# A change to a kernel

A Trainium2 kernel in raw Bass. Each change is traced through the code before it is run; then its result is given, and at the end why.

## The inputs

From the reference program:

~~~python
kernel_name = 'mk_xattn_ffn_d1_seqx_r4_0f6130'
~~~

The reference program's inputs, by name, type and shape:

~~~text
x: float32 [64, 128, 256]
ctx_768: float32 [64, 128, 192]
mask_BxS2_bk0: bool [64, 128]
L0_xattn_ln_x_g: float32 [192]
L0_xattn_ln_x_b: float32 [192]
L0_xattn_ln_l_g: float32 [256]
L0_xattn_ln_l_b: float32 [256]
L0_xattn_qn_g: float32 [64]
L0_xattn_kn_g: float32 [64]
L0_xattn_Wq: float32 [256, 256]
L0_xattn_Wkv: float32 [512, 192]
L0_xattn_Wlkv: float32 [512, 256]
L0_xattn_Wo: float32 [256, 256]
L0_xattn_bo: float32 [256]
L0_ffn_router_weight: float32 [32, 256]
L0_ffn_router_bias: float32 [32]
L0_ffn_gate_w: float32 [32, 128, 256]
L0_ffn_up_w: float32 [32, 128, 256]
L0_ffn_down_w: float32 [32, 256, 128]
L0_ffn_shared_gate_w: float32 [256, 256]
L0_ffn_shared_up_w: float32 [256, 256]
L0_ffn_shared_down_w: float32 [256, 256]
~~~

## The kernel

This version passes the check below. Parts that the changes do not touch are left out, as marked.

~~~python
import concourse.bass as bass
from concourse import mybir
from contextlib import ExitStack
P = 128
NB, D, DC = 64, 256, 192
H, DH = 4, 64
E, I, TOPK, NG = 32, 128, 4, 4
UNITS = NB // 2
T = NB * P
ROW = D + 2
TILES = (T * TOPK + E * (P - 1)) // P
SLOTS = 8
# ... lines 13 to 16 left out
LN_EPS, RMS_EPS = 1e-5, 1e-8
SCALE, ROUTE_SCALE = DH ** -0.5, 2.5
NEG = 1e30
BIG = 3e38
NOWHERE = T * TOPK + 7
class Unit:
    def __init__(self, i, par):
        self.i, self.par = i, par
        self.n = 2 * i + par
    def __add__(self, d):
        q, r = divmod(self.par + d, 2)
        return Unit(self.i + q, r)
    def exists(self):
        return 0 <= self.n < UNITS
def ge(eng, sem, value):
    if value > 0:
        eng.wait_ge(sem, value)
def upto(value, cap):
    return min(value, cap)
def at(start, n):
    return slice(start, start + n) if isinstance(start, int) else bass.ds(start, n)
def in_order(step, n):
    for s in range(n):
        step(Unit(s // 2, s % 2))
# ... lines 41 to 52 stand in the diff
          rw, rb, gate, up, down, sgate, sup, sdown, out):
    fp32, bf16, i32, u8 = mybir.dt.float32, mybir.dt.bfloat16, mybir.dt.int32, mybir.dt.uint8
# ... lines 55 to 57 left out
    with ExitStack() as c:
        def sb(name, shape, dt=fp32):
            return c.enter_context(nc.sbuf_tensor(name, shape, dt))
        def pb(name, shape):
            return c.enter_context(nc.psum_tensor(name, shape, fp32))
        def sem(name):
            return c.enter_context(nc.semaphore(name))
# ... lines 65 to 107 left out
        wj = part(2, TOPK, E)
        pay_last = part(2, TOPK, ROW)
        early = E - -(-late // D)
# ... lines 111 to 117 stand in the diff
        tri = sb("tri", [P, P], bf16)
# ... lines 119 to 121 left out
        bo_b = sb("bo_b", [P, D])
# ... lines 123 to 132 stand in the diff
        sc = sb("sc", [P, 2, E])
# ... lines 134 to 143 left out
        wts = sb("wts", [P, 2, E])
        wsum = sb("wsum", [P, 2])
        before = sb("before", [P, 2, E], bf16)
# ... lines 147 to 156 left out
        history = sb("history", [P, UNITS, E])
# ... lines 158 to 164 stand in the diff
        page_e = sb("page_e", [P, NPT])
        page_i = sb("page_i", [P, NPT], i32)
        tab_pc = sb("tab_pc", [P, NPT], i32)
# ... lines 168 to 176 left out
        consts = sem("consts")
# ... lines 178 to 181 left out
        mask_ready = sem("mask_ready")
        hats, xhat = sem("hats"), sem("xhat")
        t_x, t_c, t_k, t_q, t_n = sem("t_x"), sem("t_c"), sem("t_k"), sem("t_q"), sem("t_n")
        e_x, e_c, e_k, e_q, e_n = sem("e_x"), sem("e_c"), sem("e_k"), sem("e_q"), sem("e_n")
        pa_full, pb_full, pc_full = sem("pa_full"), sem("pb_full"), sem("pc_full")
        pa_free, pb_free, pc_free = sem("pa_free"), sem("pb_free"), sem("pc_free")
        sq_full, ss_done, scaled = sem("sq_full"), sem("ss_done"), [sem("scaled0"), sem("scaled1")]
        s_full, m_done, exp_done = sem("s_full"), sem("m_done"), sem("exp_done")
        pt_full, pt_ev = sem("pt_full"), sem("pt_ev")
        pv_full, on_done, ot_full, ot_ev = sem("pv_full"), sem("on_done"), sem("ot_full"), sem("ot_ev")
        y_full, y_done = sem("y_full"), sem("y_done")
        pay_x, lg_full, lg_exp = sem("pay_x"), sem("lg_full"), sem("lg_exp")
        ch_done, pos_full = sem("ch_done"), sem("pos_full")
# ... lines 195 to 202 stand in the diff
        table_made = sem("table_made")
# ... lines 204 to 230 left out
        block = c.enter_context(nc.Block())
# ... lines 232 to 238 stand in the diff
            return pay_mid if u.n % 3 == 1 else pay[:, 0:2] if u.n % 3 == 0 else pay[:, 2:4]
        def slots(u):
            return slot[:, 3 if u.n == UNITS - 1 else u.n % 3]
# ... lines 242 to 247 left out
        def rsqrt(link, y, v, g, t):
# ... lines 249 to 277 left out
        @block.sync
# ... lines 279 to 290 stand in the diff
                (w_lat[:, :, 0:D], wq.rearrange("(k p) n -> p k n", p=P)),
# ... lines 292 to 302 left out
            ):
                sp.dma_start(dst, src).then_inc(consts, 16)
            load(Unit(0, 1))
            for dst, src in ((w_sg, sgate), (w_su, sup), (w_sd, sdown)):
                sp.dma_start(dst[:, :, :], src.rearrange("(k p) n -> p k n", p=P)).then_inc(shared_in, 16)
# ... lines 308 to 314 left out
            def step(s):
# ... lines 316 to 319 left out
            sp.wait_ge(made, MADE)
# ... lines 321 to 323 left out
            sp.wait_ge(y_done, NB)
            for k in range(2):
                for which, w in ((0, gate), (1, up)):
                    sp.dma_start(w_gu[:, :, k, which * I:(which + 1) * I], w[:, k]).then_inc(weights_e, 16)
            sp.wait_ge(sx_done, 2 * IN_ARENA)
            sp.dma_start(w_dn[:, 0:early], down[:, 0:early]).then_inc(weights_e, 16)
            for b in range(3):
                sp.wait_ge(scat[b], scattered(b, UNITS))
            for par in range(2):
                sp.wait_ge(blank[par], BLANK_UNIT * UNITS // 2)
            sp.wait_ge(rows_ready, UNITS)
            def load_tile(t, n):
                ge(sp, xst_full, t - SLOTS + 1)
                ge(sp, dest_kept, t - SLOTS + 1)
                sp.dma_start(xs[n], lists[at(t * P, P), :]).then_inc(xs_in[n], 16)
# ... lines 339 to 342 left out
            for n in range(SLOTS):
                sp.wait_ge(y_out[n], 16 * (TILES // SLOTS))
            sp.wait_ge(dn_full, TILES)
            er_d = expert_out.rearrange("(b p k) n -> p b k n", p=P, k=TOPK)
            out_d = out.rearrange("b p n -> p b n")
            def load_er(v):
                ge(sp, dC, v - ER_DEPTH + 1)
                sp.dma_start(er[:, v % ER_DEPTH], er_d[:, at(2 * v, 2)]).then_inc(er_in[v % ER_DEPTH], 16)
            def store(v):
                sp.wait_ge(res_done, v + 1)
                sp.dma_start(out_d[:, at(2 * v, 2), :], res[:, v % 2]).then_inc(stored[v % 2], 16)
# ... lines 354 to 359 left out
            for m in stored:
                sp.wait_ge(m, 16 * UNITS // 2)
        @block.gpsimd
        def _(pool):
            pool.memset(ident[:, :], 0.0).then_inc(q3, 1)
            pool.memset(tri[:, :], 0.0).then_inc(q3, 1)
# ... lines 366 to 368 left out
            pool.memset(va[:, :], 1.0).then_inc(made, 1)
            pool.memset(mask_row[:, :, :, :, :], 0.0).then_inc(q3, 1)
# ... lines 371 to 375 left out
            pool.memset(pad[:, :, D + 1:ROW].bitcast(i32), NOWHERE).then_inc(made, 1)
# ... lines 377 to 381 left out
            pool.iota(place[:, :, :], pattern=[[P * TOPK, 2], [1, TOPK]], base=0,
                      channel_multiplier=TOPK).then_inc(made, 1)
            pool.wait_ge(q3, 3)
# ... lines 385 to 388 left out
            pool.wait_ge(made, MADE)
# ... lines 390 to 420 stand in the diff
                ge(pool, blank[u.par], BLANK_UNIT * (u.i + 1))
                paced = (u + 4).exists()
# ... lines 423 to 457 stand in the diff
                pool.indirect_dma_start(
                    expert_out, bass.IndirectOffsetOnAxis(ap=dest[:, t % DESTS, 1:2], axis=0),
                    yy[n], None, bounds_check=T * TOPK - 1, oob_is_err=False).then_inc(y_out[n], 16)
# ... lines 461 to 463 left out
        def _(pe):
            pe.wait_ge(consts, 16 * CONSTS)
            pe.wait_ge(made, MADE)
            def turn_inputs(u):
                pe.wait_ge(xhat, u.n + 1)
# ... lines 469 to 474 left out
                pe.wait_ge(hats, u.n + 1)
# ... lines 476 to 478 left out
                    m = pe.transpose(ps[1][0:KC, D + j * P:D + (j + 1) * P], c_hat[:, j, P:DC], ident[:, :])
# ... lines 480 to 487 stand in the diff
                        m = pe.transpose(ps[0][:, k * D + j * P:k * D + (j + 1) * P],
                                         paid(u)[:, j, 0, k * P:(k + 1) * P], ident[:, :])
                m.then_inc(t_n, 1)
            def project_q(u, j):
                b = 2 * u.n + j
                pe.wait_ge(e_x, u.n + 1)
# ... lines 494 to 499 left out
                m.then_inc(pa_full, 1)
            def project_kv(u, j):
# ... lines 502 to 508 left out
                pe.matmul(ps[3][:, :], cT[0:KC, 1, tok], w_ctx[0:KC, 1, :], start=False, stop=True)\
                  .then_inc(pb_full, 1)
            def project_v(u, j):
                b = 2 * u.n + j
                pe.wait_ge(e_x, u.n + 1)
# ... lines 514 to 520 left out
                m.then_inc(pc_full, 1)
            def turn_k(u, j):
                bank = ps[1 - j]
                pe.wait_ge(scaled[j], u.n + 1)
                if j == 0:
# ... lines 526 to 532 stand in the diff
                m.then_inc(t_k, 1)
            def turn_q(u):
                pe.wait_ge(e_k, 2 * u.n + 1)
# ... lines 536 to 540 left out
            def scores(u, j):
                b = 2 * u.n + j
                pe.wait_ge(mask_ready, u.n + 1)
                pe.wait_ge(e_q, u.n + 1)
                pe.wait_ge(e_k, b + 1)
# ... lines 546 to 553 left out
                m.then_inc(s_full, 1)
            def turn_probs(u, j):
                b = 2 * u.n + j
                pe.wait_ge(exp_done, b + 1)
                for key in range(2):
                    for g in range(H):
                        m = pe.transpose(psS[:, key].rearrange("p a n -> p (a n)")[:, g * P:(g + 1) * P],
                                         probs[:, j, g, key * P:(key + 1) * P], ident[:, :])
                m.then_inc(pt_full, 1)
            def mix_values(u, j):
# ... lines 564 to 573 left out
                m.then_inc(pv_full, 1)
            def turn_o(u, j):
                b = 2 * u.n + j
                pe.wait_ge(on_done, b + 1)
                for k in range(2):
                    m = pe.transpose(psO[:, k * P:(k + 1) * P], o_n[:, k * P:(k + 1) * P], ident[:, :])
                m.then_inc(ot_full, 1)
            def out_proj(u, j):
                b = 2 * u.n + j
                pe.wait_ge(ot_ev, b + 1)
                pe.wait_ge(pb_free, upto(2 * u.n + 4, NB))
                for k in range(2):
                    m = pe.matmul(ps[2 + j][:, 0:D], oT[:, k * P:(k + 1) * P], w_o[:, k, :], start=k == 0, stop=k == 1)
                m.then_inc(y_full, 1)
            def logits(u):
                pe.wait_ge(e_n, u.n + 1)
                ge(pe, ranks_read, u.n)
                pe.wait_ge(pc_free, upto(2 * u.n + 6, NB))
                for j in range(2):
                    for k in range(2):
                        m = pe.matmul(ps[4][:, D + j * E:D + (j + 1) * E], n1T[:, k, j * P:(j + 1) * P], w_r[:, k, :],
                                      start=k == 0, stop=k == 1)
                m.then_inc(lg_full, 1)
            def positions(u):
                pe.wait_ge(ch_done, u.n + 1)
                pe.wait_ge(lg_exp, upto(u.n + 1, UNITS))
                pe.wait_ge(pc_free, upto(2 * u.n + 8, NB))
# ... lines 601 to 606 left out
                    pe.matmul(o, ones_sq[:, :], before[:, u.par, :], start=False, stop=True)
# ... lines 608 to 653 stand in the diff
            for j in range(2):
                project_q(Unit(0, 0), j)
                project_kv(Unit(0, 0), j)
# ... lines 657 to 663 left out
            def shared_turn(u):
# ... lines 665 to 669 left out
                                         n1_of(u)[:, j, k * P:(k + 1) * P], ident[:, :])
# ... lines 671 to 676 stand in the diff
                        m = pe.matmul(ps[2 + mm][:, which * D:(which + 1) * D], w[:, k, mm * P:(mm + 1) * P],
# ... lines 678 to 687 left out
            def table_as_row():
                pe.wait_ge(table_made, 1)
                for q in range(NPT):
                    m = pe.matmul(ps[4][0:1, q * P:(q + 1) * P], tab_f[:, q:q + 1], ident[:, :], start=True, stop=True)
# ... lines 692 to 719 stand in the diff
# ... lines 720 to 773 left out
        def _(act):
            act.wait_ge(made, MADE)
            def normalise_x(u):
                act.wait_ge(dN, N_LINKS * (u.n + 1))
# ... lines 778 to 781 left out
                a.then_inc(xhat, 1)
            def normalise_c(u):
                ge(act, t_c, u.n)
                for j in range(2):
                    a = act.activation(c_hat[:, j, :], c_in[:, u.par, j, :],
                                       ACT.Identity, bias=nb[:, 2 + j:3 + j], scale=ra[:, 2 + j:3 + j])
# ... lines 788 to 794 stand in the diff
                               ACT.Identity, bias=nb[:, 4 + j:5 + j], scale=ra[:, 4 + j:5 + j]).then_inc(pay_x, 1)
            def inputs(u):
# ... lines 797 to 801 left out
                a.then_inc(e_x, 1)
# ... lines 803 to 806 left out
            def projected_q(u, j):
                b = 2 * u.n + j
                act.wait_ge(pa_full, b + 1)
                ge(act, ss_done, b - 1)
                act.activation(sq[:, j, 0:2 * D], ps[2][:, :], ACT.Square)
                ge(act, t_q, u.n)
                act.activation(raw[:, j, 0:2 * D], ps[2][:, :], ACT.Copy).then_inc(pa_free, 1)
            def projected_kv(u, j):
                b = 2 * u.n + j
                act.wait_ge(pb_full, b + 1)
                act.activation(sq[:, j, 2 * D:3 * D], ps[3][:, 0:D], ACT.Square).then_inc(sq_full, 1)
                act.activation(raw[:, j, 2 * D:3 * D], ps[3][:, 0:D], ACT.Copy)
                ge(act, pv_full, 2 * u.n - 3 + j)
                act.activation(vv[:, 4 * u.par + 2 * j, :, 0:DH],
                               ps[3][:, D:2 * D].rearrange("p (h d) -> p h d", d=DH), ACT.Copy).then_inc(pb_free, 1)
            def values_copy(u, j):
                b = 2 * u.n + j
                act.wait_ge(pc_full, b + 1)
                act.activation(vv[:, 4 * u.par + 2 * j + 1, :, 0:DH],
                               ps[4][:, 0:D].rearrange("p (h d) -> p h d", d=DH), ACT.Copy).then_inc(pc_free, 1)
            def exps(u, j):
                b = 2 * u.n + j
                act.wait_ge(m_done, b + 1)
                ge(act, pt_full, b - 1)
                for g in range(H):
                    a = act.activation(probs[:, j, g, :], psS[:, g // 2, g % 2], ACT.Exp,
                                       bias=nmax[:, j, g:g + 1])
                a.then_inc(exp_done, 1)
            def probs_copy(u, j):
                b = 2 * u.n + j
                act.wait_ge(pt_full, b + 1)
                ge(act, pv_full, b - 1)
                for key in range(2):
                    a = act.activation(probsT[:, j, key, :], psS[:, key].rearrange("p a n -> p (a n)"), ACT.Copy)
                a.then_inc(pt_ev, 1)
            def o_copy(u, j):
                b = 2 * u.n + j
                act.wait_ge(ot_full, b + 1)
                ge(act, y_full, b)
                act.activation(oT, psO[:, 0:D], ACT.Copy).then_inc(ot_ev, 1)
            def n1_copy(u):
                act.wait_ge(t_n, u.n + 1)
                ge(act, lg_full, u.n)
                act.activation(n1T.rearrange("p k n -> p (k n)"), ps[0][:, :], ACT.Copy).then_inc(e_n, 1)
            def logit_exp(u):
                act.wait_ge(lg_full, u.n + 1)
                ge(act, ch_done, u.n)
                act.activation(esc[:, :, :].rearrange("p j e -> p (j e)"), ps[4][:, D:D + 2 * E], ACT.Exp,
                               scale=-1.0).then_inc(lg_exp, 1)
            def k_copy(u, j):
                act.wait_ge(t_k, 2 * u.n + j + 1)
                ge(act, s_full, 2 * (u.n - 2) + j + 1)
                act.activation(kT[:, 2 * u.par + j].rearrange("p k n -> p (k n)"), ps[1 - j][:, :], ACT.Copy)\
                   .then_inc(e_k, 1)
            def q_copy(u):
                act.wait_ge(t_q, u.n + 1)
# ... lines 863 to 905 stand in the diff
                    inputs(s + 2)
            normalise_x(Unit(0, 0))
            normalise_c(Unit(0, 0))
            act.wait_ge(consts, 16 * CONSTS)
# ... lines 910 to 933 left out
            def shared_silu(u, mm):
                act.wait_ge(sgu_full, 2 * u + mm + 1)
                ge(act, sd_full, 2 * (u - 1))
                act.activation(gated(u)[:, mm, :], ps[2 + mm][:, 0:D], ACT.Silu).then_inc(ssg_done, 1)
            last = Unit(UNITS // 2 - 1, 1)
            act.wait_ge(scat[1], scattered(1, UNITS - 1))
            norm_again(0)
            turned(0)
            for u in range(EARLY):
                if u + 1 < EARLY:
# ... lines 944 to 962 stand in the diff
            act.wait_ge(weights_e, 16 * 5)
            act.wait_ge(sd_full, 2 * EARLY)
# ... lines 965 to 1005 left out
        def _(dve):
            dve.wait_ge(made, MADE)
            def chain(order, per_unit, u):
                n = [0]
                def link(ins):
                    n[0] += 1
                    ins.then_inc(order, 1)
# ... lines 1013 to 1019 stand in the diff
                    dve.bn_stats(stats[:, j, :], x1[:, at(2 * run.n + j, 1), :].rearrange("p a n -> p (a n)"))
                    m = dve.bn_stats(stats[:, 2 + j, :], c_in[:, run.par, j, :])
                m.then_inc(dI, 1)
            def x1_statistics(run):
# ... lines 1024 to 1030 stand in the diff
                    link(m)
                else:
                    link(dve.bn_stats(stats[:, 4, :], c_in[:, run.par, 0, :]))
# ... lines 1034 to 1037 left out
                link(m)
# ... lines 1039 to 1076 stand in the diff
                ge(dve, exp_done, b - 1)
                dve.tensor_reduce(nmax[:, j, :], psS[:, :, :, :].rearrange("p r k n -> p (r k) n"), AX, ALU.max,
                                  negate=True).then_inc(m_done, 1)
            def normalise_o(u, j):
                b = 2 * u.n + j
                dve.wait_ge(pv_full, b + 1)
                ge(dve, ot_full, b)
                o = psO[:, 0:H * (DH + 1)].rearrange("p (g d) -> p g d", d=DH + 1)
                dve.reciprocal(rden[:, :], o[:, :, DH]).then_inc(dS, 1)
                dve.wait_ge(dS, b + 1)
                dve.tensor_tensor(o_n.rearrange("p (k r d) -> p r k d", k=2, r=2),
                                  o[:, :, 0:DH].rearrange("p (r k) d -> p r k d", k=2),
                                  rden[:, :].rearrange("p (r k o) -> p r k o", k=2, o=1).to_broadcast([P, 2, 2, DH]),
                                  ALU.mult).then_inc(on_done, 1)
            def residual(u, j):
                b = 2 * u.n + j
                dve.wait_ge(y_full, b + 1)
# ... lines 1094 to 1107 stand in the diff
                link(dve.tensor_scalar(esc[:, :, :], esc[:, :, :], 1.0, None, ALU.add))
                link(dve.reciprocal(sc[:, :, :], esc[:, :, :]))
                link(dve.tensor_tensor(sfc[:, :, :], sc[:, :, :], rb_b[:, :, :].to_broadcast([P, 2, E]), ALU.add))
# ... lines 1111 to 1114 left out
            def best_groups(u):
# ... lines 1116 to 1125 left out
            def best_experts(u):
# ... lines 1127 to 1140 left out
            def choose_experts(u):
# ... lines 1142 to 1151 left out
            def read_ranks(u):
                dve.wait_ge(pos_full, u.n + 1)
                rank = ps[4][:, D + 2 * E:D + 4 * E].rearrange("p (j e) -> p j e", j=2)
                both = [P, 2, E]
                dve.tensor_tensor(later[:, :, :], rank, kept[:, :, :].to_broadcast(both), ALU.is_ge)
                dve.scalar_tensor_tensor(code[:, :, :], rank, 1.0, off[:, :, :].to_broadcast(both), ALU.add, ALU.add)
                dve.tensor_scalar(need_i[:, :], ps[4][:, D + 4 * E:D + 5 * E], float(P - 1), None, ALU.add)\
                   .then_inc(ranks_read, 1)
            def assign(u):
                link, n = chain(dR, R_LINKS, u)
# ... lines 1162 to 1168 stand in the diff
                link(dve.tensor_tensor(new[:, :, :], need[:, :, :], kept[:, :, :], ALU.subtract))
# ... lines 1170 to 1175 stand in the diff
                link(dve.scalar_tensor_tensor(moved[:, :, :], new[:, :, :], 0.0, delta[:, :, :], ALU.is_gt, ALU.mult))
                dve.tensor_tensor(code[:, :, :], code[:, :, :], later[:, :, :], ALU.add)
# ... lines 1178 to 1183 left out
                link(m)
# ... lines 1185 to 1231 stand in the diff
            dve.wait_ge(consts, 16 * CONSTS)
            dve.tensor_tensor(gqk[:, 0:1], gqk[:, 1:2], gqk[:, 2:3], ALU.mult).then_inc(gains, 1)
            dve.wait_ge(gains, 1)
            dve.tensor_scalar(gqk[:, 0:1], gqk[:, 0:1], SCALE, None, ALU.mult).then_inc(gains, 1)
            dve.wait_ge(gains, 2)
# ... lines 1237 to 1245 stand in the diff
                g = gated(u)[:, mm, :]
                dve.tensor_tensor(g, g, ps[2 + mm][:, D:2 * D], ALU.mult).then_inc(sh_done, 1)
            dbank = [psS[:, 0].rearrange("p a n -> p (a n)"), psS[:, 1].rearrange("p a n -> p (a n)")]
            def add_shared(u):
                for j in range(2):
                    dve.wait_ge(sd_full, 2 * u + j + 1)
                    xb = x1[:, 2 * u + j, :]
                    dve.tensor_tensor(xb, xb, dbank[j][:, 0:D], ALU.add).then_inc(sx_done, 1)
            def shared_step(u):
                shared_hidden(u, 0)
                shared_hidden(u, 1)
# ... lines 1257 to 1268 stand in the diff
            read_ranks(last + -1)
            assign(last + -1)
            shared_step(2)
            top_scores(last)
            best_groups(last)
# ... lines 1274 to 1280 stand in the diff
                m = dve.tensor_scalar(hist_j[:, :], history[:, :, :].rearrange("p u e -> p (u e)"), first[:, q:q + 1],
                                      0.0, ALU.is_le, ALU.add, accum_out=page_e[:, q:q + 1])
# ... lines 1283 to 1285 left out
            dve.wait_ge(dB, NPT + 1)
# ... lines 1287 to 1293 stand in the diff
            add_shared(EARLY - 1)
# ... lines 1295 to 1305 left out
            def keep_dest(t, n):
                dve.wait_ge(xs_in[n], arrived(t))
                ge(dve, y_out[n], left(t - (DESTS - SLOTS)))
                dve.tensor_copy(dest[:, t % DESTS, :], xs[n][:, D:ROW].bitcast(i32)).then_inc(dest_kept, 1)
# ... lines 1310 to 1318 left out
            def sum_rows(v):
                dve.wait_ge(er_in[v % ER_DEPTH], 16 * (v // ER_DEPTH + 1))
                four = er[:, v % ER_DEPTH]
                dve.tensor_tensor(e2, four[:, :, 0:2, :], four[:, :, 2:4, :], ALU.add).then_inc(dC, 1)
                dve.wait_ge(dC, v + 1)
                dve.tensor_tensor(esum, e2[:, :, 0, :], e2[:, :, 1, :], ALU.add).then_inc(dD, 1)
# ... lines 1325 to 1327 left out
                dve.tensor_tensor(res[:, v % 2], esum, x1[:, at(2 * v, 2), :], ALU.add).then_inc(res_done, 1)
# ... lines 1329 to 1368 left out
~~~

## The check

Each version is built for the chip and then run in the instruction-level simulator with its race detector on. The run must end, and the outputs must be finite and agree with the reference within bounds. A version can fail by a data race, a semaphore race, a deadlock, NaN or inf, wrong values, a read of memory that it has not written, or a refusal by the build. The simulator fills memory that was never written with NaN and refuses most reads of bytes that still belong to an earlier tile.

## Change 1, to the kernel above

~~~diff
--- before.py
+++ after.py
@@ -41,12 +41,11 @@
 RSQRT_STEPS = 8
 N_LINKS = 4 + RSQRT_STEPS
 G_LINKS, C_LINKS, R_LINKS = 8, 13, 23
-K_LINKS = 1 + RSQRT_STEPS
 BLANK_UNIT = 16 * 2 * TOPK // FILL
 CONSTS = 20
 MADE = 17
 DESTS = 16
-EARLY = 9
+EARLY = 7
 IN_ARENA = 4
 ER_DEPTH = 4
 def build(nc, x, ctx, mask, ln_x_g, ln_x_b, ln_l_g, ln_l_b, qn_g, kn_g, wq, wkv, wlkv, wo, bo,
@@ -111,7 +110,7 @@
         w_gu = arena[:, 0:E * 2 * D].rearrange("p (e k n) -> p e k n", e=E, k=2)
         w_dn = arena[:, E * 2 * D:E * 3 * D].rearrange("p (e n) -> p e n", e=E)
         pay = sb("pay", [P, 4, TOPK, ROW])
-        mask_u8 = sb("mask_u8", [1, 2, 2, P], u8)
+        mask_u8 = sb("mask_u8", [1, 4, 2, P], u8)
         mask_row = sb("mask_row", [1, 2, 2, 2, 2 * P], bf16)
         ones_row = sb("ones_row", [1, P], bf16)
         ones_sq = sb("ones_sq", [P, P], bf16)
@@ -123,10 +122,8 @@
         rb_b = sb("rb_b", [P, 1, E])
         stats = sb("stats", [P, 6, 6])
         mv = sb("mv", [P, 6, 2])
-        va, ra, nb = sb("va", [P, 18]), sb("ra", [P, 18]), sb("nb", [P, 6])
-        ss, rq = sb("ss", [P, 12]), sb("rq", [P, 12])
-        ry, rt = sb("ry", [P, 18]), sb("rt", [P, 18])
-        ky = sb("ky", [P, 2, 12])
+        va, ra, nb = sb("va", [P, 30]), sb("ra", [P, 30]), sb("nb", [P, 6])
+        ry, rt = sb("ry", [P, 30]), sb("rt", [P, 30])
         nmax = sb("nmax", [P, 2, H])
         rden = sb("rden", [P, H])
         esc = sb("esc", [P, 2, E])
@@ -158,7 +155,6 @@
         code = sb("code", [P, 2, E])
         code2 = sb("code2", [P, 2, E])
         c8 = sb("c8", [P, 2, 8])
-        w4 = sb("w4", [P, 2, TOPK])
         slot = sb("slot", [P, 4, 2, TOPK], i32)
         place = sb("place", [P, 2, TOPK], i32)
         first = sb("first", [P, NPT])
@@ -195,8 +191,8 @@
         before_done = sem("before_done")
         rows_ready = sem("rows_ready")
         scat = [sem("scat0"), sem("scat1"), sem("scat2")]
-        dI, dK, dN, dR, dS = sem("dI"), sem("dK"), sem("dN"), sem("dR"), sem("dS")
-        q3, weighed = sem("q3"), sem("weighed")
+        dI, dN, dR, dS = sem("dI"), sem("dN"), sem("dR"), sem("dS")
+        q3 = sem("q3")
         placed = sem("placed")
         biased = sem("biased")
         ranks_read = sem("ranks_read")
@@ -232,7 +228,7 @@
         def scaling(j):
             heads = raw[:, j, :].rearrange("p (g d) -> p g d", d=DH)
             return (heads, heads,
-                    (ra[:, 6:18] if j == 0 else rq).rearrange("p (g o) -> p g o", o=1).to_broadcast([P, 12, DH]))
+                    ra[:, 6 + 12 * j:18 + 12 * j].rearrange("p (g o) -> p g o", o=1).to_broadcast([P, 12, DH]))
         def paid(u):
             if u.n == UNITS - 1:
                 return pay_last
@@ -279,12 +275,12 @@
         def _(sp):
             def load(u):
                 ge(sp, hats, u.n - 1)
-                ge(sp, mask_ready, u.n - 1)
+                ge(sp, mask_ready, u.n - 3)
                 sp.dma_start(x1[:, at(2 * u.n, 2), :],
                              x[at(2 * u.n, 2)].rearrange("j p n -> p j n")).then_inc(loaded[u.par], 16)
                 sp.dma_start(c_in[:, u.par], ctx[at(2 * u.n, 2)].rearrange("j p n -> p j n"))\
                   .then_inc(loaded[u.par], 16)
-                sp.dma_start(mask_u8[0:1, u.par], mask[0:1, at(2 * u.n, 2), :])\
+                sp.dma_start(mask_u8[0:1, u.n % 4], mask[0:1, at(2 * u.n, 2), :])\
                   .then_inc(loaded[u.par], 16)
             load(Unit(0, 0))
             for dst, src in (
@@ -390,31 +386,22 @@
             def mask_bias(u):
                 ge(pool, loaded[u.par], 48 * (u.i + 1))
                 ge(pool, s_full, 2 * (u.n - 1))
-                pool.tensor_scalar(mask_row[0:1, u.par, :, 0, 0:P], mask_u8[0:1, u.par], NEG, -NEG,
-                                   ALU.mult, ALU.add)
-                pool.tensor_scalar(mask_row[0:1, u.par, :, 1, 0:P], mask_u8[0:1, u.par], NEG, -NEG,
-                                   ALU.mult, ALU.add).then_inc(mask_ready, 1)
+                pool.tensor_scalar(mask_row[0:1, u.par, :, :, 0:P],
+                                   mask_u8[0:1, u.n % 4].rearrange("o j (k n) -> o j k n", k=1).to_broadcast([1, 2, 2, P]),
+                                   NEG, -NEG, ALU.mult, ALU.add).then_inc(mask_ready, 1)
             def add_bias(u):
-                ge(pool, hats, u.n + 1)
+                ge(pool, xhat, u.n + 1)
+                ge(pool, s_full, 2 * u.n - 1)
                 xu = x1[:, at(2 * u.n, 2), :]
                 pool.tensor_tensor(xu, xu, bo_b[:, :].rearrange("p (o n) -> p o n", o=1).to_broadcast([P, 2, D]),
                                    ALU.add).then_inc(biased, 1)
             def places(u):
                 ge(pool, pay_x, 2 * u.n + 2)
-                ge(pool, placed, 2 * u.n)
-                pool.tensor_copy(paid(u)[:, :, :, D + 1:ROW].bitcast(i32),
-                                 place[:, :, :].rearrange("p j (k o) -> p j k o", o=1)).then_inc(placed, 1)
-                ge(pool, placed, 2 * u.n + 1)
-                pool.tensor_scalar(place[:, :, :], place[:, :, :], float(2 * P * TOPK), None, ALU.add)\
-                    .then_inc(placed, 1)
-            def weights(u):
-                ge(pool, dR, R_LINKS * (u.n + 1))
-                pool.tensor_tensor(paid(u)[:, :, :, D:D + 1],
-                                   w4[:, :, :].rearrange("p j (k o) -> p j k o", o=1),
-                                   wsum[:, :].rearrange("p (j k o) -> p j k o", k=1, o=1).to_broadcast([P, 2, TOPK, 1]),
-                                   ALU.mult).then_inc(weighed, 1)
+                pool.tensor_scalar(paid(u)[:, :, :, D + 1:ROW].bitcast(i32),
+                                   place[:, :, :].rearrange("p j (k o) -> p j k o", o=1),
+                                   float(u.n * 2 * P * TOPK), None, ALU.add).then_inc(placed, 1)
             def scatter(u):
-                ge(pool, weighed, u.n + 1)
+                ge(pool, placed, u.n + 1)
                 ge(pool, rows_ready, u.n + 1)
                 if u.n == 0:
                     pool.wait_ge(blank_start, 16 * E // FILL)
@@ -423,35 +410,32 @@
                 for j in range(2):
                     for k in range(TOPK):
                         if paced and (j, k) == (0, 2):
-                            pool.wait_ge(pa_full, 2 * u.n + 9)
+                            pool.wait_ge(pb_full, 2 * u.n + 10)
                         if paced and (j, k) == (0, 3):
-                            pool.wait_ge(pc_full, 2 * u.n + 9)
+                            pool.wait_ge(s_full, 2 * u.n + 8)
                         if paced and (j, k) == (1, 0):
-                            pool.wait_ge(pt_full, 2 * u.n + 7)
+                            pool.wait_ge(pv_full, 2 * u.n + 7)
                         if paced and (j, k) == (1, 1):
-                            pool.wait_ge(pa_full, 2 * u.n + 10)
+                            pool.wait_ge(pt_full, 2 * u.n + 8)
                         if paced and (j, k) == (1, 2):
-                            pool.wait_ge(s_full, 2 * u.n + 8)
+                            pool.wait_ge(pv_full, 2 * u.n + 8)
                         if paced and (j, k) == (1, 3):
-                            pool.wait_ge(pv_full, 2 * u.n + 7)
+                            pool.wait_ge(y_full, 2 * u.n + 7)
                         pool.indirect_dma_start(
                             lists, bass.IndirectOffsetOnAxis(ap=slots(u)[:, j, k:k + 1], axis=0),
                             paid(u)[:, j, k, :], None).then_inc(scat[u.n % 3], 16)
             def step(s):
-                if (s + 2).exists():
-                    add_bias(s + 2)
-                if (s + -2).exists():
-                    places(s + -2)
-                if (s + 2).exists():
-                    mask_bias(s + 2)
-                if (s + -2).exists():
-                    weights(s + -2)
-                    scatter(s + -2)
+                a, r = s + 1, s + -3
+                if a.exists():
+                    add_bias(a)
+                    mask_bias(a)
+                if r.exists():
+                    places(r)
+                    scatter(r)
             mask_bias(Unit(0, 0))
-            mask_bias(Unit(0, 1))
+            pool.wait_ge(consts, 16 * CONSTS)
             add_bias(Unit(0, 0))
-            add_bias(Unit(0, 1))
-            in_order(step, UNITS + 2)
+            in_order(step, UNITS + 3)
             def scatter_tile(t, n):
                 pool.wait_ge(dest_kept, t + 1)
                 pool.wait_ge(yy_done, t + 1)
@@ -480,8 +464,8 @@
                 m.then_inc(t_c, 1)
             def turn_n1(u):
                 pe.wait_ge(pay_x, 2 * u.n + 2)
-                pe.wait_ge(e_x, upto(u.n + 3, UNITS))
-                pe.wait_ge(e_k, upto(2 * u.n + 4, NB))
+                pe.wait_ge(e_x, upto(u.n + 4, UNITS))
+                pe.wait_ge(e_k, upto(2 * u.n + 6, NB))
                 ge(pe, e_n, u.n)
                 for j in range(2):
                     for k in range(2):
@@ -526,7 +510,7 @@
                     pe.wait_ge(e_c, u.n + 1)
                 else:
                     pe.wait_ge(e_x, u.n + 1)
-                    ge(pe, e_n, u.n - 1)
+                    ge(pe, e_n, u.n - 2)
                 for k in range(2):
                     pe.transpose(bank[:, k * D:k * D + P], raw[:, j, 2 * D + k * P:2 * D + (k + 1) * P], ident[:, :])
                     m = pe.transpose(bank[:, k * D + P:(k + 1) * D], raw[:, j, D + k * P:D + (k + 1) * P], ident[:, :])
@@ -608,46 +592,38 @@
                 pe.matmul(ps[4][:, D + 4 * E:D + 5 * E], ones_sq[:, :], before[:, 1 - u.par, :],
                           start=True, stop=True).then_inc(pos_full, 1)
             def step(s):
-                a, cc, r = s + 1, s + -1, s + -2
-                if s.exists():
-                    scores(s, 0)
+                a, cc, r = s + 1, s + -2, s + -3
+                scores(s, 0)
+                if r.exists():
+                    positions(r)
                 if a.exists():
                     project_q(a, 0)
                     project_kv(a, 0)
-                    project_v(a, 0)
-                if s.exists():
-                    turn_probs(s, 0)
-                if a.exists():
                     project_q(a, 1)
-                if s.exists():
-                    scores(s, 1)
-                if a.exists():
-                    project_kv(a, 1)
-                if s.exists():
-                    mix_values(s, 0)
-                    turn_probs(s, 1)
-                    turn_o(s, 0)
-                if a.exists():
-                    project_v(a, 1)
-                if a.exists():
-                    turn_k(a, 0)
-                if s.exists():
-                    mix_values(s, 1)
-                if r.exists():
-                    positions(r)
+                turn_probs(s, 0)
                 if cc.exists():
                     turn_n1(cc)
-                if s.exists():
-                    out_proj(s, 0)
-                    turn_o(s, 1)
-                if a.exists():
-                    turn_k(a, 1)
+                if a.exists():
+                    project_kv(a, 1)
                 if cc.exists():
                     logits(cc)
+                scores(s, 1)
+                if a.exists():
+                    project_v(a, 0)
+                mix_values(s, 0)
+                turn_probs(s, 1)
+                turn_o(s, 0)
+                if a.exists():
+                    project_v(a, 1)
+                mix_values(s, 1)
+                out_proj(s, 0)
+                if a.exists():
+                    turn_k(a, 0)
+                    turn_k(a, 1)
+                turn_o(s, 1)
                 if a.exists():
                     turn_q(a)
-                if s.exists():
-                    out_proj(s, 1)
+                out_proj(s, 1)
                 if (s + 2).exists():
                     turn_inputs(s + 2)
             turn_inputs(Unit(0, 0))
@@ -671,6 +647,8 @@
                 m.then_inc(nt_full, 1)
             def shared_up(u, mm):
                 pe.wait_ge(nt_ev, u + 1)
+                if u == 0:
+                    pe.wait_ge(y_done, NB - 1 + mm)
                 ge(pe, sh_done, 2 * u - 1 + mm)
                 for which, w in ((0, w_sg), (1, w_su)):
                     for k in range(2):
@@ -692,28 +670,31 @@
                 m.then_inc(table_row, 1)
             last = Unit(UNITS // 2 - 1, 1)
             pe.wait_ge(shared_in, 16 * 3)
-            pe.wait_ge(y_done, NB - 1)
+            positions(last + -2)
             shared_turn(0)
             for u in range(EARLY + 1):
+                if u == 4:
+                    positions(last)
                 if u < EARLY:
                     shared_up(u, 0)
+                if u == 1:
+                    turn_n1(last)
                 if u + 1 < EARLY:
                     shared_turn(u + 1)
                 if u == 0:
-                    pe.wait_ge(y_done, NB)
+                    turn_n1(last + -1)
+                if u == 2:
+                    logits(last)
                 if u < EARLY:
                     shared_up(u, 1)
+                if u == 0:
+                    logits(last + -1)
+                if u == 1:
+                    positions(last + -1)
                 if u == EARLY:
                     table_as_row()
                 if u >= 1:
                     shared_down(u - 1)
-                if u == 1:
-                    turn_n1(last)
-                    positions(last + -1)
-                if u == 2:
-                    logits(last)
-                if u == 4:
-                    positions(last)
             pe.wait_ge(rows_ready, UNITS)
             pe.wait_ge(sh_done, 2 * EARLY)
             pe.wait_ge(sx_done, 2 * EARLY)
@@ -788,7 +769,7 @@
                 a.then_inc(hats, 1)
             def rows_to_scatter(u, j):
                 if j == 0:
-                    act.wait_ge(dN, N_LINKS * (u.n + 4))
+                    act.wait_ge(dN, N_LINKS * (u.n + 5))
                     if u.n != UNITS - 1:
                         ge(act, scat[u.n % 3], scattered(u.n % 3, u.n))
                 act.activation(paid(u)[:, j, :, 0:D], x1[:, at(2 * u.n + j, 1), :].to_broadcast([P, TOPK, D]),
@@ -863,43 +844,40 @@
                 act.activation(qT[:, u.par].rearrange("p k j n -> p (k j n)"), ps[1][:, :], ACT.Copy,
                                scale=gqk[:, 0:1]).then_inc(e_q, 1)
             def step(s):
-                a, cc = s + 1, s + -1
-                if s.exists():
-                    exps(s, 0)
-                if a.exists():
-                    projected_q(a, 0)
-                    projected_kv(a, 0)
-                    values_copy(a, 0)
-                if s.exists():
-                    probs_copy(s, 0)
-                if a.exists():
-                    projected_q(a, 1)
+                a, cc = s + 1, s + -2
                 if cc.exists():
                     rows_to_scatter(cc, 0)
-                if s.exists():
-                    exps(s, 1)
+                exps(s, 0)
+                if a.exists():
+                    projected_q(a, 0)
+                if cc.exists():
+                    rows_to_scatter(cc, 1)
+                if a.exists():
+                    projected_kv(a, 0)
+                    projected_q(a, 1)
+                probs_copy(s, 0)
+                if cc.exists():
+                    n1_copy(cc)
                 if a.exists():
                     projected_kv(a, 1)
+                if cc.exists():
+                    logit_exp(cc)
                 if (s + 2).exists():
                     normalise_x(s + 2)
-                if s.exists():
-                    probs_copy(s, 1)
-                    o_copy(s, 0)
+                    normalise_c(s + 2)
+                if a.exists():
+                    values_copy(a, 0)
+                exps(s, 1)
+                probs_copy(s, 1)
+                o_copy(s, 0)
                 if a.exists():
                     values_copy(a, 1)
                     k_copy(a, 0)
-                if cc.exists():
-                    rows_to_scatter(cc, 1)
-                if (s + 2).exists():
-                    normalise_c(s + 2)
-                if cc.exists():
-                    n1_copy(cc)
-                if s.exists():
-                    o_copy(s, 1)
-                if a.exists():
                     k_copy(a, 1)
-                if cc.exists():
-                    logit_exp(cc)
+                else:
+                    rows_to_scatter(s + -1, 0)
+                    rows_to_scatter(s + -1, 1)
+                o_copy(s, 1)
                 if a.exists():
                     q_copy(a)
                 if (s + 2).exists():
@@ -944,19 +922,22 @@
                     if u + 1 == IN_ARENA:
                         act.wait_ge(scat[2], scattered(2, UNITS))
                     norm_again(u + 1)
+                if u == 0:
+                    n1_copy(last + -1)
                 if u == 1:
                     act.wait_ge(blank_start, 16 * E // FILL)
                     for par in range(2):
                         act.wait_ge(blank[par], BLANK_UNIT * UNITS // 2)
                 shared_silu(u, 0)
+                if u == 1:
+                    n1_copy(last)
                 if u + 1 < EARLY:
                     turned(u + 1)
                 shared_silu(u, 1)
                 if u == 0:
                     rows_to_scatter(last, 0)
                     rows_to_scatter(last, 1)
-                if u == 1:
-                    n1_copy(last)
+                    logit_exp(last + -1)
                 if u == 2:
                     logit_exp(last)
             act.wait_ge(table_in, 1)
@@ -1013,7 +994,7 @@
                     ge(dve, order, per_unit * u.n + n[0])
                 return link, n
             def parts_of(run):
-                return run.exists(), (run + -3).exists()
+                return run.exists(), (run + -4).exists()
             def input_statistics(run):
                 ge(dve, loaded[run.par], 48 * (run.i + 1))
                 for j in range(2):
@@ -1024,7 +1005,7 @@
                 link, n = chain(dN, N_LINKS, run)
                 new, old = parts_of(run)
                 if old:
-                    u = run + -3
+                    u = run + -4
                     ge(dve, y_done, 2 * u.n + 2)
                     for j in range(2):
                         m = dve.bn_stats(stats[:, 4 + j, :], x1[:, at(2 * u.n + j, 1), :].rearrange("p a n -> p (a n)"))
@@ -1039,38 +1020,37 @@
             def square_sums(u, j):
                 b = 2 * u.n + j
                 dve.wait_ge(sq_full, b + 1)
-                dve.tensor_reduce(va[:, 6:18] if j == 0 else ss[:, :],
+                dve.tensor_reduce(va[:, 6 + 12 * j:18 + 12 * j],
                                   sq[:, j, :].rearrange("p (g d) -> p g d", d=DH), AX, ALU.add).then_inc(ss_done, 1)
-                dve.wait_ge(ss_done, b + 1)
             def norms(run):
                 link, n = chain(dN, N_LINKS, run)
                 n[0] = 2
                 new, old = parts_of(run)
-                heads = run + -1
+                heads = run + -2
                 if new:
                     dve.tensor_scalar(va[:, 0:2], mv[:, 0:2, 1], 1.0 + LN_EPS, LN_EPS * LN_EPS, ALU.mult, ALU.add)
                 lo, hi = 2 if new else 4, 6 if old else 4
                 if hi > lo:
                     m = dve.tensor_scalar(va[:, lo:hi], mv[:, lo:hi, 1], LN_EPS, None, ALU.add)
                 if heads.exists():
-                    square_sums(heads, 0)
-                    v = va[:, 6:18]
+                    dve.wait_ge(ss_done, 2 * heads.n + 2)
+                    v = va[:, 6:30]
                     m = dve.tensor_scalar(v, v, 1.0 / DH, RMS_EPS * RMS_EPS, ALU.mult, ALU.max)
                 link(m)
                 lo = 0 if new else 4
-                top = 18 if heads.exists() else hi
+                top = 30 if heads.exists() else hi
                 ge(dve, hats, upto(run.n, UNITS))
-                ge(dve, pay_x, 2 * (run.n - 3))
+                ge(dve, pay_x, 2 * (run.n - 4))
                 rsqrt(link, ra[:, lo:top], va[:, lo:top], ry[:, lo:top], rt[:, lo:top])
                 if old:
-                    u = run + -3
+                    u = run + -4
                     dve.scalar_tensor_tensor(mr[:, at(2 * u.n, 2), 0], mv[:, 4:6, 0], -1.0, ra[:, 4:6], ALU.mult, ALU.mult)
                     dve.tensor_copy(mr[:, at(2 * u.n, 2), 1:2], ra[:, 4:6].rearrange("p (j o) -> p j o", o=1))
                 link(dve.scalar_tensor_tensor(nb[:, lo:hi], mv[:, lo:hi, 0], -1.0, ra[:, lo:hi], ALU.mult, ALU.mult))
                 assert n[0] == N_LINKS
-            def scale_first(u):
-                dve.wait_ge(pb_free, 2 * u.n + 1)
-                dve.tensor_tensor(*scaling(0), ALU.mult).then_inc(scaled[0], 1)
+            def scale_heads(u, j):
+                dve.wait_ge(pb_free, 2 * u.n + j + 1)
+                dve.tensor_tensor(*scaling(j), ALU.mult).then_inc(scaled[j], 1)
             def maxima(u, j):
                 b = 2 * u.n + j
                 dve.wait_ge(s_full, b + 1)
@@ -1094,14 +1074,6 @@
                 dve.wait_ge(biased, u.n + 1)
                 xb = x1[:, at(b, 1), :].rearrange("p a n -> p (a n)")
                 dve.tensor_tensor(xb, xb, ps[2 + j][:, 0:D], ALU.add).then_inc(y_done, 1)
-            def scale_second(u):
-                link, n = chain(dK, K_LINKS, u)
-                v = ss[:, :]
-                link(dve.tensor_scalar(v, v, 1.0 / DH, RMS_EPS * RMS_EPS, ALU.mult, ALU.max))
-                rsqrt(link, rq[:, :], v, ky[:, 0, :], ky[:, 1, :])
-                assert n[0] == K_LINKS
-                dve.wait_ge(pb_free, 2 * u.n + 2)
-                dve.tensor_tensor(*scaling(1), ALU.mult).then_inc(scaled[1], 1)
             def top_scores(u):
                 link, n = chain(dR, R_LINKS, u)
                 dve.wait_ge(lg_exp, u.n + 1)
@@ -1162,7 +1134,7 @@
                 n[0] = C_LINKS
                 both = [P, 2, E]
                 dve.wait_ge(ranks_read, u.n + 1)
-                ge(dve, weighed, u.n)
+                dve.wait_ge(pay_x, 2 * u.n + 2)
                 dve.tensor_reduce(wsum[:, :], wts[:, :, :], AX, ALU.add)
                 link(dve.tensor_scalar(need[:, 0, :], need_i[:, :], 7, 7, ALU.logical_shift_right, ALU.logical_shift_left))
                 dve.tensor_scalar(wsum[:, :], wsum[:, :], 1e-20, 1.0 / ROUTE_SCALE, ALU.add, ALU.mult)
@@ -1170,6 +1142,8 @@
                 dve.reciprocal(wsum[:, :], wsum[:, :])
                 link(dve.tensor_tensor_scan(given[:, u.par, :], ones_e[:, :], new[:, 0, :],
                                             given[:, 1 - u.par, E - 1:E], ALU.mult, ALU.add))
+                dve.tensor_tensor(wts[:, :, :], wts[:, :, :],
+                                  wsum[:, :].rearrange("p (j o) -> p j o", o=1).to_broadcast(both), ALU.mult)
                 link(dve.tensor_tensor(off_n[:, :, :], given[:, u.par:u.par + 1, :], need[:, :, :], ALU.subtract))
                 link(dve.tensor_tensor(delta[:, :, :], off_n[:, :, :], off[:, :, :], ALU.subtract))
                 dve.tensor_tensor(later[:, :, :], later[:, :, :], delta[:, :, :].to_broadcast(both), ALU.mult)
@@ -1185,47 +1159,42 @@
                 for j in range(2):
                     for k in range(TOPK):
                         m = dve.scalar_tensor_tensor(wj[:, j, k, :], code2[:, j, :], c8[:, j, k:k + 1], wts[:, j, :],
-                                                     ALU.is_equal, ALU.mult, accum_out=w4[:, j, k:k + 1])
+                                                     ALU.is_equal, ALU.mult, accum_out=paid(u)[:, j, k, D:D + 1])
                 link(m)
                 dve.tensor_scalar(slots(u), c8[:, :, 0:TOPK], -1.0, None, ALU.add).then_inc(rows_ready, 1)
                 assert n[0] == R_LINKS, n[0]
             def step(s):
-                a, r = s + 1, s + -2
-                run = s + 2
-                if s.exists():
-                    maxima(s, 0)
+                a, cc, r = s + 1, s + -2, s + -3
+                run = s + 3
+                maxima(s, 0)
+                if r.exists():
+                    read_ranks(r)
+                    assign(r)
                 if run.exists():
                     input_statistics(run)
                 if any(parts_of(run)):
                     x1_statistics(run)
+                if a.exists():
+                    square_sums(a, 0)
+                if cc.exists():
+                    top_scores(cc)
+                maxima(s, 1)
+                if a.exists():
+                    square_sums(a, 1)
+                normalise_o(s, 0)
+                if any(parts_of(run)) or a.exists():
                     norms(run)
                 if a.exists():
-                    scale_first(a)
-                if s.exists():
-                    maxima(s, 1)
-                if r.exists():
-                    top_scores(r)
-                if r.exists():
-                    best_groups(r)
-                if s.exists():
-                    normalise_o(s, 0)
-                if r.exists():
-                    best_experts(r)
-                    choose_experts(r)
-                if a.exists():
-                    square_sums(a, 1)
-                if a.exists():
-                    scale_second(a)
-                if s.exists():
-                    normalise_o(s, 1)
-                if r.exists():
-                    read_ranks(r)
-                if s.exists():
-                    residual(s, 0)
-                if r.exists():
-                    assign(r)
-                if s.exists():
-                    residual(s, 1)
+                    scale_heads(a, 0)
+                    scale_heads(a, 1)
+                normalise_o(s, 1)
+                if cc.exists():
+                    best_groups(cc)
+                residual(s, 0)
+                if cc.exists():
+                    best_experts(cc)
+                    choose_experts(cc)
+                residual(s, 1)
             input_statistics(Unit(0, 0))
             x1_statistics(Unit(0, 0))
             norms(Unit(0, 0))
@@ -1237,9 +1206,13 @@
             input_statistics(Unit(0, 1))
             x1_statistics(Unit(0, 1))
             norms(Unit(0, 1))
-            scale_first(Unit(0, 0))
+            input_statistics(Unit(1, 0))
+            x1_statistics(Unit(1, 0))
+            square_sums(Unit(0, 0), 0)
             square_sums(Unit(0, 0), 1)
-            scale_second(Unit(0, 0))
+            norms(Unit(1, 0))
+            scale_heads(Unit(0, 0), 0)
+            scale_heads(Unit(0, 0), 1)
             in_order(step, UNITS)
             def shared_hidden(u, mm):
                 dve.wait_ge(ssg_done, 2 * u + mm + 1)
@@ -1257,12 +1230,14 @@
                 if u >= 1:
                     add_shared(u - 1)
             last = Unit(UNITS // 2 - 1, 1)
-            x1_statistics(last + 3)
-            norms(last + 3)
+            x1_statistics(last + 4)
+            norms(last + 4)
+            read_ranks(last + -2)
+            assign(last + -2)
             shared_hidden(0, 0)
+            shared_hidden(0, 1)
             top_scores(last + -1)
             best_groups(last + -1)
-            shared_hidden(0, 1)
             best_experts(last + -1)
             choose_experts(last + -1)
             shared_step(1)
@@ -1274,7 +1249,6 @@
             best_experts(last)
             choose_experts(last)
             shared_step(3)
-            shared_step(4)
             read_ranks(last)
             assign(last)
             for q in range(NPT):
@@ -1287,7 +1261,7 @@
             dve.tensor_scalar(tab_pc[:, :], page_i[:, :], E - 1, None, ALU.bitwise_and).then_inc(dB, 1)
             dve.wait_ge(dB, NPT + 2)
             dve.tensor_copy(tab_f[:, :], tab_pc[:, :]).then_inc(table_made, 1)
-            for u in range(5, EARLY):
+            for u in range(4, EARLY):
                 shared_step(u)
             dve.wait_ge(table_row, 1)
             dve.tensor_copy(tab[0:1, :], ps[4][0:1, 0:NPT * P]).then_inc(table_in, 1)
~~~

### Trace

1. Hunks, in order.
 - Constants: K_LINKS goes, EARLY 9→7.
 - mask_u8 has 4 slots. va/ra/ry/rt widen to 30. ss, rq, ky, w4, dK and weighed go.
 - scaling(j) reads ra[6+12j:18+12j].
 - SP load: mask_ready u-3, slot u.n%4.
 - Pool: mask_bias is one instruction; add_bias waits on xhat and s_full; places is stateless; weights goes; scatter waits on placed; pacing is new; steps run UNITS+3.
 - PE: turn_n1 waits shift, turn_k waits e_n u-2, step and tail reorder; y_done moves into shared_up.
 - ACT: rows_to_scatter waits dN·(u+5); step and tail reorder.
 - DVE: statistics lag 4, one norms for both halves, weights folded into wts with accum_out into the row, step, prologue and tail reorder.

2. Mask slots. load(u) writes slot u%4 after mask_ready ≥ u-3, so mask_bias(u-4) has read it; u=4 needs 1. mask_row[par] was last read by scores(u-2); s_full ≥ 2(u-1) covers both halves. The new operand [1,2,2,P], with a broadcast source, matches the output [1,2,2,128]. SBUF on Pool is legal. Closed.

3. add_bias. Only normalise_x reads raw x1 after the statistics, and xhat u+1 follows it. bo_b arrives under consts; the added `pool.wait_ge(consts, 16 * CONSTS)` precedes the first add. s_full 2u-1 for u=1 is scores(0,0), which needs only mask 0. Closed.

4. Row contents. Index: `float(u.n * 2 * P * TOPK)` is at most 31·1024, plus place below 1024, under 2^24. It equals the former running sum. Weight: wts is multiplied by wsum after the reciprocal, with a link wait between reduce, scale, reciprocal and multiply, and link(off_n) before the readers. accum_out writes column D under `pay_x, 2u+2`; rows_to_scatter had waited for the scatter that last used this buffer (unit u-3). Scatter waits on placed u+1 and rows_ready u+1, and rows_ready follows `link(m)`. Unit 31 uses pay_last. Closed.

5. Norm widths. Runs: 0, 1, 2 in the prologue, then s+3. Run 2 has heads 0, and square_sums(0,0),(0,1) precede it; run 3 has heads 1 = a at s=0. Run 33 (s=30) has heads 31; run 34 (s=31) has none, as does a. Columns 4:6 are read before old exists: va is memset to 1.0 over `va[:, :]`, now 30 wide. `dve.wait_ge(ss_done, 2 * heads.n + 2)` replaces the waits removed from square_sums. nb/ra reuse: hats ≥ s+3 and pay_x ≥ 2(s-1), so rows of s-2 are done. Rows of s-2 wait N·(s+3), meaning run s+2, from DVE step s-1. Closed.

6. Could the prologue hang? DVE input_statistics(2) needs load(2), which needs hats 1; norms(2) needs hats 2 and sq_full 2, all before scale_heads(0). ACT lines 910-933 are left out, so whether normalise(1) precedes k_copy(0) is not printed. Nothing printed makes a cycle.

7. Steady step s as a cycle test. ACT rows(s-2,0) needs scat of unit s-5, issued in Pool step s-2 and paced by PE step s-2: pb_full 2s, y_full 2s-3. PE positions(s-3) needs choose_experts(s-3) of DVE step s-1. turn_n1(s-2) needs rows(s-2,1), which ACT puts after projected_q(a,0), already issued by PE. logits(s-2) needs n1_copy after probs_copy(s,0), and read_ranks(s-3) after maxima(s,0). DVE top_scores needs logit_exp, before exps(s,1) on ACT. norms(s+3) needs normalise_c(s+2), also before exps(s,1). turn_k(a,0) comes after norms; turn_o(s,1) comes after scale_heads and normalise_o(s,1). ACT copies k (both halves) before o_copy(s,1), as PE issues them. No cycle.

8. PSUM banks. The Trainium skill (PSUM page) says two engines in one bank and quadrant collide whatever the columns, so whole banks count.
 - ps[0]: turn_n1(s-2) waits e_x s+2 and e_k 2s+2, the inputs of s+1 and k of s; turn_k(a,1) waits e_n s-1, exactly n1_copy(s-2).
 - ps[2]/ps[3]: out_proj waits pb_free 2s+4, unit s+1's second half. In the tail shared_up(0,mm) waits y_done 63 and 64, replacing the removed waits.
 - ps[4]: positions(s-3) waits pc_free 2s+2, lg_exp s-2; logits(s-2) waits ranks_read s-2 and pc_free 2s+2.

9. Is project_v(a,0), writing ps[4] after logits(s-2), held until logit_exp(s-2) has read it? Formerly logit_exp(s-2) preceded inputs(s+1) on ACT, so e_x implied it; now it comes later. Lines 514-520 of project_v are left out. A wait lg_exp ≥ u-2 there would fit both orders, since in both logits(s-2) is the last earlier logits. The deciding line is not printed; a residual risk.

10. Tail. ACT's last step emits rows(30) in the else branch with dN·35, from run 34 of the same step, and norms(35) needs pay_x 62, which that gives. PE: positions(29), shared_turn(0), shared_up(0,0), shared_turn(1), turn_n1(30), shared_up(0,1), logits(30). ACT n1_copy(30) precedes silu(0,0); its producer follows shared_turn(1), whose norm_again(1) is earlier on ACT. rows(31) follows silu(0,1); turn_n1(31) comes at u=1. positions(30) needs choose_experts(30), after logit_exp(30). logits(31) needs read_ranks(30), after shared_step(1), whose add_shared(0) needs shared_down(0), at the end of u=1. positions(31) at u=4 needs choose_experts(31), before shared_step(3), which needs nothing on PE later than shared_down(2) of u=3. table_as_row at u=7 follows table_made; shared_steps 4 to 6 feed u=5 to 7. No cycle.

11. before[par] is overwritten by choose_experts(s-2) after read_ranks(s-3) waited on pos_full. slot[u%3] is rewritten in assign(u+3), after pay_x and hence scat of u. EARLY appears in loop bounds and waits consistently; the late shared units' loop is not printed. Space: the four widened tiles add 192 B, ss, rq and ky return 192 B, w4 returns 32 B, the mask adds 512 B. Net small.

12. Weighing: the printed orders close. The riskiest new access is the ps[0] overwrite by turn_k(a,1), closed by `ge(pe, e_n, u.n - 2)`; the ps[4] overwrite in project_v and the ACT prologue rest on unprinted lines. A pass is forecast, a data race on ps[4] being the main alternative.

Verdict before the run: it passes the check (chance of passing: 74 in 100).

### Result

The version passed the check. It also gave the right result on a Trainium2 chip.

## Why change 1 passed

A near version failed with a data race:

~~~text
RaceCondition: Single-core race (core 0)
READ(bo_b) without proper synchronization with prior op WRITE(bo_b) that updates consts to 304, but this READ only waited on consts >= 0. The prior op is SDMA packets on HWDGE queue of SP (qSPDynamicHW) engines 0,1,2,3,4,5,6,7,8,9,10,11,12,13,14,15 (#21 on engine 0).
Prior Instruction I-73 :  SP DMACopy out=[dt.float32@bo_b_set:[[256, 128], [1, 256]]] in=[dt.float32@in_bo_set:[[0, 128], [1, 256]]] queue=qSPDynamicHW mode=Copy oob_is_err=True cce_op=AluOpType.bypass single_packet=False ant_dge_precooked=True  update:S[consts]+=16
[cut]
~~~

From that version to this one:

~~~diff
--- before.py
+++ after.py
@@ -433,6 +433,7 @@
                     places(r)
                     scatter(r)
+            mask_bias(Unit(0, 0))
+            pool.wait_ge(consts, 16 * CONSTS)
             add_bias(Unit(0, 0))
-            mask_bias(Unit(0, 0))
             in_order(step, UNITS + 3)
             def scatter_tile(t, n):
~~~

The tightest place is Pool's first read of `bo_b`. One line keeps it right: `pool.wait_ge(consts, 16 * CONSTS)`, a wait for 320, stands before `add_bias(Unit(0, 0))`.

The waits inside `add_bias` do not cover `bo_b`. `xhat` ≥ 1 comes from `normalise_x(Unit(0, 0))`, which ACT issues before its own `consts` wait, and `s_full` gives no wait for unit 0.

The near version differs by lacking that Pool wait and by issuing `mask_bias(Unit(0, 0))` after the add. Its message names the read of `bo_b`, the DMA write that takes `consts` to 304, and a reader that waited only for 0. The missing wait decides it: `mask_bias(Unit(0, 0))` waits only for `loaded[0]`, whose loads SP issues before the `consts` DMAs, so its place gives `bo_b` no cover.

The kernel before the change had no printed Pool wait on `consts` there either. Its likely cover was `mask_bias(Unit(0, 1))` ahead of the first add. That waits for `loaded[1]` to reach 48, from loads issued on SP after the `consts` DMAs. The Trainium skill (DMA page) says a semaphore increment lands only after every earlier write from that SDMA engine, and 128-partition loads use all 16 engines. The change moves that mask into `step`, after the first add. This cover is inferred; no run isolates it.

The governing rule, that a read must be synchronised with the DMA write it depends on, comes from the message.

The trace in hindsight. Step 3 decided it: "the added `pool.wait_ge(consts, 16 * CONSTS)` precedes the first add". It did not say what protected `bo_b` before the change, and step 12 ranked the `ps[0]` overwrite as riskier than this read.

The recounted thresholds hold: `e_k` 2s+2, `dN` times 35, `pay_x` 62, and 192 B added against 192 B returned.

Step 6 rests partly on the left-out ACT prologue and step 9 on left-out lines of `project_v`, where a wait on `lg_exp` was a guess. The pass settles for the checker that the prologue does not hang and that no `ps[4]` race is reported; the right result on the chip is one run. Which line orders `ps[4]` stays unprinted.

To carry over. When a prologue is reordered or shortened, check for each DMA-loaded constant whether a removed or moved wait was its only cover on that engine, and find the wait on its own semaphore before the first read.
